# A change to a kernel

A Trainium2 kernel in raw Bass. Each change is traced through the code before it is run; then its result is given, and at the end why.

## The inputs

From the reference program:

~~~python
kernel_name = 'mk_dlrm_tower_d1_rec_r8_f29b60'
~~~

The reference program's inputs, by name, type and shape:

~~~text
r_dense_features: float32 [2048, 128]
ids: int32 [2048, 26]
tbl_0: float32 [1000, 128]
tbl_1: float32 [125000, 128]
tbl_2: float32 [12500, 128]
tbl_3: float32 [1250, 128]
tbl_4: float32 [12500, 128]
tbl_5: float32 [1000, 128]
tbl_6: float32 [1250, 128]
tbl_7: float32 [1000, 128]
tbl_8: float32 [1000, 128]
tbl_9: float32 [1000, 128]
tbl_10: float32 [12500, 128]
tbl_11: float32 [1000, 128]
tbl_12: float32 [1250, 128]
tbl_13: float32 [1250, 128]
tbl_14: float32 [1250, 128]
tbl_15: float32 [1000, 128]
tbl_16: float32 [1000, 128]
tbl_17: float32 [12500, 128]
tbl_18: float32 [1250, 128]
tbl_19: float32 [1250, 128]
tbl_20: float32 [1000, 128]
tbl_21: float32 [1000, 128]
tbl_22: float32 [1250, 128]
tbl_23: float32 [1000, 128]
tbl_24: float32 [1250, 128]
tbl_25: float32 [12500, 128]
W_top1: float32 [607, 512]
b_top1: float32 [512]
W_top2: float32 [512, 256]
b_top2: float32 [256]
W_top3: float32 [256, 1]
~~~

## The kernel

This version passes the check below.

~~~python
from contextlib import ExitStack
import numpy as np
import concourse.bass as bass
from concourse import mybir
F32 = mybir.dt.float32
F32R = mybir.dt.float32r
F16 = mybir.dt.float16
I32 = mybir.dt.int32
ALU = mybir.AluOpType
ACT = mybir.ActivationFunctionType
P = 128
TABLES = 26
N = TABLES + 1
B = 2048
HOT_ROWS = 1000
HOT = 8
ROWS = [1000, 125000, 12500, 1250, 12500, 1000, 1250, 1000, 1000, 1000, 12500, 1000, 1250, 1250, 1250, 1000, 1000,
        12500, 1250, 1250, 1000, 1000, 1250, 1000, 1250, 12500]
HOT_TABLES = [f for f in range(TABLES) if ROWS[f] == HOT_ROWS][:HOT]
GATHERED_TABLES = [f for f in range(TABLES) if f not in HOT_TABLES]
GATHERED = len(GATHERED_TABLES)
FEATURES = [0] + [1 + f for f in GATHERED_TABLES + HOT_TABLES]
HOT_FEATURE = 1 + GATHERED
HOT_P = 125
HOT_STEPS = HOT_ROWS // HOT_P
HALF_STEPS = HOT_STEPS // 2
LOOKUPS = 2 * HOT
TILE_COUNT = B // P
GROUP = 256
GROUPS = B // GROUP
TILES = GROUP // P
SLOTS = 2 * TILES
HALF = N // 2
UNITS = HALF + 1
CHUNKS = 3
UNIT_P = UNITS * N // CHUNKS
H1, H2 = 512, 256
H1_CHUNKS, H2_CHUNKS = H1 // P, H2 // P
BLOCK = 4
BLOCK_COLS = BLOCK * N
TILE_BLOCKS = P // BLOCK
GROUP_BLOCKS = GROUP // BLOCK
BANK_BLOCKS = 512 // BLOCK_COLS
ROUND_BLOCKS = BANK_BLOCKS
TILE_ROUNDS = TILE_BLOCKS // ROUND_BLOCKS
ROUNDS = TILES * TILE_ROUNDS
PER_BANK = 4
TILE_BANKS = -(-HOT_FEATURE // PER_BANK)
TRANSPOSE_USES = TILES * TILE_BANKS
MLP_USES = H1_CHUNKS + H2_CHUNKS + 1
STEPS = [
    "B0 G0 Q0 G1 H0 G2 H1 Q1 H2 G3 H3 Q2 G4 H4 S0 Q3 W0 G5 H5 W1 M0 G6 W2 M1 G7 M2 Q4 M3 H6 M4 M5".split(),
    "G0 M6 H7 G1 Q0 H8 G2 H9 Q1 G3 H10 G4 H11 Q2 G5 H12 W3 Q3 G6 H13 W4 H14 G7 Q4 H15".split(),
]
LAST_STEPS = [
    "G0 G1 G2 G3 G4 G5 G6 G7 S0 M0 M1 M2 M3 Q0 M4 Q1 M5 Q2 M6 Q3 Q4".split(),
    "G0 G1 G2 G3 G4 G5 G6 G7".split(),
]
FIRST_STEPS = "H0 H1 H2 Q0 H3 H4 H5 Q1 H6 H7 H8 Q2 H9 H10 H11 Q3 H12 H13 Q4 H14 H15".split()
WIDE = 32
def dlrm_tower(nc, dense, ids, hot_ids, row_numbers, tables, w1_dense, w1_again, w1_units, b1, w2, b2, w3, identity, late_rows, bounce, y):
    ctx = ExitStack()
    with ctx:
        def sb(name, shape, dtype):
            return ctx.enter_context(nc.sbuf_tensor(name, shape, dtype))
        def ps(name, shape):
            return ctx.enter_context(nc.psum_tensor(name, shape, F32))
        def sem(name):
            return ctx.enter_context(nc.semaphore(name))
        identity_sb = sb("identity_sb", [P, P], F32)
        late_sb = sb("late_sb", [P, HALF], I32)
        w1d_sb = sb("w1d_sb", [P, H1], F32)
        w1u_hi = sb("w1u_hi", [UNIT_P, CHUNKS, H1], F32R)
        w1u_lo = sb("w1u_lo", [UNIT_P, CHUNKS, H1], F32R)
        w2_hi = sb("w2_hi", [P, H1_CHUNKS, H2], F32R)
        w2_lo = sb("w2_lo", [P, H1_CHUNKS, H2], F32R)
        w3_sb = sb("w3_sb", [P, H2_CHUNKS], F32)
        b1_sb = sb("b1_sb", [P, H1_CHUNKS], F32)
        b2_sb = sb("b2_sb", [P, H2_CHUNKS], F32)
        ids_sb = sb("ids_sb", [P, SLOTS, TABLES], I32)
        rows = sb("rows", [P, TILES, HOT_FEATURE, P], F32)
        hot_ids_sb = sb("hot_ids_sb", [P, B], F16)
        selector = sb("selector", [P, HOT], F16)
        row_numbers_sb = sb("row_numbers_sb", [HOT_P, HOT_STEPS], F32)
        table_hi = sb("table_hi", [HOT_P, HOT, HOT_STEPS, P], F32R)
        table_lo = sb("table_lo", [HOT_P, HOT, HOT_STEPS, P], F32R)
        one_hot = sb("one_hot", [HOT_P, 2, HALF_STEPS, GROUP], F32R)
        embed_t = sb("embed_t", [P, SLOTS, P, WIDE], F32)
        units = sb("units", [P, 2, UNITS, GROUP_BLOCKS], F32)
        packed_hi = sb("packed_hi", [UNIT_P, CHUNKS, GROUP], F32R)
        packed_lo = sb("packed_lo", [UNIT_P, CHUNKS, GROUP], F32R)
        hidden1_hi = sb("hidden1_hi", [P, H1_CHUNKS, GROUP], F32R)
        hidden1_lo = sb("hidden1_lo", [P, H1_CHUNKS, GROUP], F32R)
        scratch = sb("scratch", [P, 4, GROUP], F32)
        y_sb = sb("y_sb", [P, TILE_COUNT], F32)
        packed_raw = scratch[0:UNIT_P, 0:CHUNKS, :]
        hidden1_raw = scratch[:, 0:2, :]
        hidden2 = scratch[:, 2:4, :]
        y_rows = scratch[0:TILE_COUNT, 0, 0:P]
        raw_tables = []
        for k in range(HOT):
            place = embed_t[0:HOT_P, TILES:SLOTS].rearrange("p t b f -> p (t b f)")
            at = place[:, k * HOT_STEPS * P:(k + 1) * HOT_STEPS * P]
            raw_tables.append(at.rearrange("p (j d) -> p j d", d=P))
        landing = [scratch[:, 0:2, :].rearrange("p c b -> p (c b)"), scratch[:, 2:4, :].rearrange("p c b -> p (c b)"),
                   units[:, 1].rearrange("p k q -> p (k q)")[:, 0:H1]]
        w1a_sb = landing[2]
        transpose_ps = ps("transpose_ps", [P, 2, PER_BANK, P])
        gram_ps = ps("gram_ps", [P, 2, 512])
        hot_ids_ps = ps("hot_ids_ps", [P, 512])
        hot_ps = ps("hot_ps", [P, 512])
        mlp_ps = ps("mlp_ps", [P, 2, 512])
        weights_loaded = sem("weights_loaded")
        pieces_loaded = sem("pieces_loaded")
        const_loaded = sem("const_loaded")
        ids_loaded = [sem(f"ids_loaded{i}") for i in range(SLOTS)]
        gathered = [[sem(f"gathered{i}_{u}") for u in range(TILE_BANKS)] for i in range(TILES)]
        dense_loaded = [sem(f"dense_loaded{i}") for i in range(TILES)]
        raw_loaded = [sem(f"raw_loaded{k}") for k in range(HOT)]
        hi_split = sem("hi_split")
        lo_split = sem("lo_split")
        hot_ids_zeroed = sem("hot_ids_zeroed")
        hot_ids_loaded = sem("hot_ids_loaded")
        selector_ready = sem("selector_ready")
        hot_ids_ready = sem("hot_ids_ready")
        one_hot_ready = sem("one_hot_ready")
        hot_ready = sem("hot_ready")
        hot_copied = sem("hot_copied")
        padding_zeroed = sem("padding_zeroed")
        weights_hi = sem("weights_hi")
        weights_lo = sem("weights_lo")
        w1_summed = sem("w1_summed")
        gathers_begun = sem("gathers_begun")
        rounds_begun = sem("rounds_begun")
        transposed = sem("transposed")
        embed_copied = sem("embed_copied")
        gram_ready = sem("gram_ready")
        late_copied = sem("late_copied")
        early_copied = sem("early_copied")
        units_stored = sem("units_stored")
        units_packed = sem("units_packed")
        units_hi = sem("units_hi")
        units_lo = sem("units_lo")
        hidden1_split = sem("hidden1_split")
        mlp_ready = sem("mlp_ready")
        mlp_copied = sem("mlp_copied")
        y_stored = sem("y_stored")
        pieces = [(landing[c][0:UNIT_P], w1u_hi[:, c, :], w1u_lo[:, c, :]) for c in range(CHUNKS)]
        pieces.append((scratch[:, :, :], w2_hi[:, :, :], w2_lo[:, :, :]))
        def features(u):
            return range(PER_BANK * u, min(HOT_FEATURE, PER_BANK * (u + 1)))
        def gathers(u):
            return [f for f in features(u) if f > 0]
        def gram_slot(i):
            return gram_ps[:, i % 2, 0:BANK_BLOCKS * BLOCK_COLS].rearrange("p (q s m) -> p q s m", s=BLOCK, m=N)
        def unit_slot(buf, s, r, first, last):
            at = units[32 * s:32 * s + 32, buf, first:last, r * ROUND_BLOCKS:(r + 1) * ROUND_BLOCKS]
            return at.rearrange("p k q -> p q k")
        block = ctx.enter_context(nc.Block())
        @block.sync
        def _(sp):
            def load_ids(t, slot):
                sp.dma_start(ids_sb[:, slot, :], ids[bass.ds(t * P, P), :]).then_inc(ids_loaded[slot], 16)
            def load_dense(t, t2):
                sp.dma_start(rows[:, t2, 0, :], dense[bass.ds(t * P, P), :]).then_inc(dense_loaded[t2], 16)
            def load_hot_table(k):
                sp.dma_start(raw_tables[k], tables[HOT_TABLES[k]].rearrange("(p j) d -> p j d", p=HOT_P)).then_inc(
                    raw_loaded[k], 16)
            def pack(g, buf):
                sp.wait_ge(early_copied, ROUNDS * (g + 1))
                for s in range(BLOCK):
                    sp.dma_start(bounce.rearrange("(n k) (s q) -> s n k q", n=N, s=BLOCK)[s],
                                 units[32 * s:32 * s + N, buf, :, :]).then_inc(units_stored, 16)
                sp.wait_ge(units_stored, 16 * BLOCK * (g + 1))
                sp.dma_start(packed_raw, bounce.rearrange("(p c) b -> p c b", c=CHUNKS)).then_inc(units_packed, 16)
            def group(g, buf, loads=(True, True)):
                for t2 in range(TILES):
                    if loads[0]:
                        sp.wait_ge(transposed, TRANSPOSE_USES * g + TILE_BANKS * (t2 + 1))
                        load_dense(TILES * (g + 1) + t2, t2)
                    if loads[1]:
                        load_ids(TILES * (g + 2) + t2, buf * TILES + t2)
                pack(g, buf)
            load_ids(0, 0)
            sp.dma_start(identity_sb[:, :], identity).then_inc(const_loaded, 16)
            sp.dma_start(row_numbers_sb[:, :], row_numbers).then_inc(const_loaded, 16)
            load_hot_table(0)
            load_hot_table(1)
            for slot in range(1, SLOTS):
                load_ids(slot, slot)
            for t2 in range(TILES):
                load_dense(t2, t2)
            sp.dma_start(late_sb[:, :], late_rows).then_inc(const_loaded, 16)
            for k in range(2, HOT):
                load_hot_table(k)
            for c in range(CHUNKS):
                sp.dma_start(pieces[c][0], w1_units.rearrange("(p c) h -> c p h", c=CHUNKS)[c]).then_inc(pieces_loaded, 16)
            sp.dma_start(w1d_sb[:, :], w1_dense).then_inc(weights_loaded, 16)
            sp.dma_start(b1_sb[:, :], b1).then_inc(weights_loaded, 16)
            sp.dma_start(b2_sb[:, :], b2).then_inc(weights_loaded, 16)
            sp.dma_start(w3_sb[:, :], w3).then_inc(weights_loaded, 16)
            sp.wait_ge(weights_lo, CHUNKS)
            sp.dma_start(scratch[:, :, :], w2.rearrange("(c p) h -> p c h", p=P)).then_inc(weights_loaded, 16)
            sp.dma_start(w1a_sb, w1_again).then_inc(weights_loaded, 16)
            with sp.Fori(0, GROUPS // 2 - 1) as i:
                group(2 * i, 0)
                group(2 * i + 1, 1)
            group(GROUPS - 2, 0, loads=(True, False))
            group(GROUPS - 1, 1, loads=(False, False))
            sp.wait_ge(mlp_copied, MLP_USES * GROUPS + 2)
            sp.dma_start(y.rearrange("(t p) c -> t (p c)", p=P), y_rows).then_inc(y_stored, 16)
            sp.wait_ge(y_stored, 16)
        @block.gpsimd
        def _(pool):
            def gather(i, slot, first):
                t2 = slot % TILES
                pool.wait_ge(ids_loaded[slot], 16 * (i + 1))
                if not first:
                    pool.sem_inc(gathers_begun, 1)
                for u in range(TILE_BANKS):
                    if not first:
                        pool.wait_ge(transposed, TILE_BANKS * (SLOTS * i + slot - TILES) + u + 1)
                        pool.sem_inc(gathers_begun, 1)
                    for f in gathers(u):
                        table = GATHERED_TABLES[f - 1]
                        nc.gpsimd.indirect_dma_start(
                            rows[:, t2, f, :], None, tables[table],
                            bass.IndirectOffsetOnAxis(ids_sb[:, slot, table:table + 1], 0)).then_inc(gathered[t2][u], 16)
            pool.wait_ge(hot_ids_zeroed, 1)
            nc.gpsimd.dma_start(hot_ids_sb[0:HOT, :], hot_ids).then_inc(hot_ids_loaded, 16)
            for slot in range(SLOTS):
                gather(0, slot, slot < TILES)
            with pool.Fori(1, TILE_COUNT // SLOTS) as i:
                for slot in range(SLOTS):
                    gather(i, slot, False)
        def next_tile(g, buf, t2):
            return (g, buf, 1) if t2 == 0 else (g + 1, 1 - buf, 0)
        @block.scalar
        def _(act):
            def embed_copy(g, buf, t2, u):
                use = t2 * TILE_BANKS + u
                act.wait_ge(transposed, TRANSPOSE_USES * g + use + 1)
                f = features(u)
                out = embed_t[:, buf * TILES + t2, :, f[0]:f[-1] + 1].rearrange("p b n -> p n b")
                nc.scalar.copy(out, transpose_ps[:, use % 2, 0:len(f), :]).then_inc(embed_copied, 1)
            def mlp_copy(g, buf, m):
                act.wait_ge(mlp_ready, MLP_USES * g + m + 1)
                src = mlp_ps[:, m % 2, 0:GROUP]
                if m < H1_CHUNKS:
                    if m >= 2:
                        act.wait_ge(hidden1_split, H1_CHUNKS * g + m - 1)
                    nc.scalar.activation(hidden1_raw[:, m % 2, :], src, ACT.Relu, bias=b1_sb[:, m:m + 1])
                    nc.scalar.activation(hidden1_hi[:, m, :], src, ACT.Relu, bias=b1_sb[:, m:m + 1]).then_inc(mlp_copied, 1)
                elif m < H1_CHUNKS + H2_CHUNKS:
                    c = m - H1_CHUNKS
                    nc.scalar.activation(hidden2[:, c, :].rearrange("p (q s) -> p s q", s=BLOCK),
                                         src.rearrange("p (s q) -> p s q", s=BLOCK),
                                         ACT.Relu, bias=b2_sb[:, c:c + 1]).then_inc(mlp_copied, 1)
                else:
                    nc.scalar.copy(y_sb[:, bass.ds(g * TILES, TILES)], src[:, 0:TILES]).then_inc(mlp_copied, 1)
            def units_upper(g):
                act.wait_ge(units_packed, 16 * (g + 1))
                nc.scalar.copy(packed_hi[:, :, :], packed_raw).then_inc(units_hi, 1)
            def late_columns(g, buf, r):
                act.wait_ge(gram_ready, ROUNDS * g + r + 1)
                for s in range(BLOCK):
                    last = nc.scalar.copy(unit_slot(buf, s, r, 0, UNITS), gram_slot(r)[32 * s:32 * s + 32, :, s, HALF:N])
                last.then_inc(late_copied, 1)
            def hot_copy(g, k, buf):
                act.wait_ge(hot_ready, LOOKUPS * g + 2 * (k + 1))
                out = embed_t[:, buf * TILES:(buf + 1) * TILES, :, HOT_FEATURE + k]
                nc.scalar.copy(out, hot_ps[:, 0:GROUP].rearrange("p (t b) -> p t b", t=TILES)).then_inc(hot_copied, 1)
            def group(g, buf, steps, mlp_before=True):
                for t2 in range(TILES):
                    for step, n in [(x[0], int(x[1:])) for x in steps[t2]]:
                        if step == "G":
                            late_columns(g, buf, t2 * TILE_ROUNDS + n)
                        elif step == "Q":
                            embed_copy(*next_tile(g, buf, t2), n)
                        elif step == "H" and n % 2 == 1:
                            hot_copy(g + 1, n // 2, 1 - buf)
                        elif step == "S" and mlp_before:
                            units_upper(g - 1)
                        elif step == "M" and mlp_before:
                            mlp_copy(g - 1, 1 - buf, n)
                        elif step == "W" and not mlp_before and n < len(pieces):
                            weights_upper(n)
            act.sem_inc(mlp_copied, 1)
            def split_hi(k):
                act.wait_ge(raw_loaded[k], 16)
                nc.scalar.copy(table_hi[:, k], raw_tables[k]).then_inc(hi_split, 1)
            def weights_upper(n):
                if n < CHUNKS:
                    act.wait_ge(pieces_loaded, 16 * CHUNKS)
                else:
                    act.wait_ge(weights_loaded, 16 * 6)
                loaded, hi, _ = pieces[n]
                nc.scalar.copy(hi, loaded).then_inc(weights_hi, 1)
            split_hi(0)
            for step, n in [(x[0], int(x[1:])) for x in FIRST_STEPS]:
                if step == "H" and n % 2 == 0 and n // 2 + 1 < HOT:
                    split_hi(n // 2 + 1)
                elif step == "H" and n % 2 == 1:
                    hot_copy(0, n // 2, 0)
                elif step == "Q":
                    embed_copy(0, 0, 0, n)
            group(0, 0, STEPS, False)
            with act.Fori(0, GROUPS // 2 - 1) as i:
                group(2 * i + 1, 1, STEPS)
                group(2 * i + 2, 0, STEPS)
            group(GROUPS - 1, 1, LAST_STEPS)
            units_upper(GROUPS - 1)
            for m in range(MLP_USES):
                mlp_copy(GROUPS - 1, 1, m)
            act.wait_ge(mlp_ready, MLP_USES * GROUPS + 1)
            nc.scalar.copy(y_rows, mlp_ps[0:TILE_COUNT, 1, 0:P]).then_inc(mlp_copied, 1)
        @block.vector
        def _(dve):
            def early_columns(g, buf, r):
                dve.wait_ge(late_copied, ROUNDS * g + r + 1)
                dve.sem_inc(rounds_begun, 1)
                for s in range(BLOCK):
                    rows_taken = late_sb[32 * s:32 * s + 32, None, :].to_broadcast([32, BANK_BLOCKS, HALF])
                    last = nc.vector.copy_predicated(unit_slot(buf, s, r, 1, UNITS), rows_taken,
                                                     gram_slot(r)[32 * s:32 * s + 32, :, s, 0:HALF])
                last.then_inc(early_copied, 1)
            def make_one_hot(g, n, first=False):
                k, half = n // 2, n % 2
                if not first:
                    dve.wait_ge(hot_ready, LOOKUPS * g + n - 1)
                if half == 0:
                    dve.wait_ge(hot_ids_ready, HOT * g + k + 1)
                steps = slice(half * HALF_STEPS, (half + 1) * HALF_STEPS)
                ids_over = hot_ids_ps[0:HOT_P, None, 0:GROUP].to_broadcast([HOT_P, HALF_STEPS, GROUP])
                numbers_over = row_numbers_sb[:, steps, None].to_broadcast([HOT_P, HALF_STEPS, GROUP])
                nc.vector.tensor_tensor(one_hot[:, half], ids_over, numbers_over, ALU.is_equal).then_inc(one_hot_ready, 1)
            def lower(whole, hi, lo):
                return nc.vector.tensor_tensor(lo, whole, hi.bitcast(F32), ALU.subtract)
            def split_lo(k):
                dve.wait_ge(hi_split, k + 1)
                lower(raw_tables[k], table_hi[:, k], table_lo[:, k]).then_inc(lo_split, 1)
            def units_lower(g):
                dve.wait_ge(units_hi, g + 1)
                lower(packed_raw, packed_hi[:, :, :], packed_lo[:, :, :]).then_inc(units_lo, 1)
            def hidden1_lower(g, m):
                dve.wait_ge(mlp_copied, MLP_USES * g + m + 2)
                lower(hidden1_raw[:, m % 2, :], hidden1_hi[:, m, :], hidden1_lo[:, m, :]).then_inc(hidden1_split, 1)
            def group(g, buf, steps, mlp_before=True):
                for t2 in range(TILES):
                    for step, n in [(x[0], int(x[1:])) for x in steps[t2]]:
                        if step == "G":
                            early_columns(g, buf, t2 * TILE_ROUNDS + n)
                        elif step == "B":
                            make_one_hot(g + 1, 0)
                            make_one_hot(g + 1, 1)
                        elif step == "H" and n + 2 < LOOKUPS:
                            make_one_hot(g + 1, n + 2)
                        elif step == "S" and mlp_before:
                            units_lower(g - 1)
                        elif step == "M" and mlp_before and n < H1_CHUNKS:
                            hidden1_lower(g - 1, n)
                        elif step == "W" and not mlp_before and n < len(pieces):
                            dve.wait_ge(weights_hi, n + 1)
                            lower(*pieces[n]).then_inc(weights_lo, 1)
                        elif step == "W" and not mlp_before and n == len(pieces):
                            dve.wait_ge(weights_loaded, 16 * 6)
                            nc.vector.tensor_tensor(w1d_sb[:, :], w1d_sb[:, :], w1a_sb, ALU.add).then_inc(w1_summed, 1)
            nc.vector.memset(hot_ids_sb[:, :], 0.0).then_inc(hot_ids_zeroed, 1)
            dve.wait_ge(const_loaded, 16 * 3)
            nc.vector.tensor_copy(selector[:, :], identity_sb[:, 0:HOT]).then_inc(selector_ready, 1)
            make_one_hot(0, 0, first=True)
            split_lo(0)
            make_one_hot(0, 1, first=True)
            for step, n in [(x[0], int(x[1:])) for x in FIRST_STEPS]:
                if step == "H" and n % 2 == 0 and n // 2 + 1 < HOT:
                    split_lo(n // 2 + 1)
                if step == "H" and n + 2 < LOOKUPS:
                    make_one_hot(0, n + 2)
            dve.wait_ge(lo_split, HOT)
            for slot in range(SLOTS):
                last = nc.vector.memset(embed_t[:, slot, :, N:WIDE], 0.0)
            last.then_inc(padding_zeroed, 1)
            group(0, 0, STEPS, False)
            with dve.Fori(0, GROUPS // 2 - 1) as i:
                group(2 * i + 1, 1, STEPS)
                group(2 * i + 2, 0, STEPS)
            group(GROUPS - 1, 1, LAST_STEPS)
            units_lower(GROUPS - 1)
            for m in range(H1_CHUNKS):
                hidden1_lower(GROUPS - 1, m)
        @block.tensor
        def _(pe):
            def transposes(g, buf, t2, u, first=False):
                use = t2 * TILE_BANKS + u
                if u == 0:
                    pe.wait_ge(dense_loaded[t2], 16 * (g + 1))
                pe.wait_ge(gathered[t2][u], 16 * len(gathers(u)) * (g + 1))
                if not (first and use < 2):
                    pe.wait_ge(embed_copied, TRANSPOSE_USES * g + use - 1)
                for i, f in enumerate(features(u)):
                    last = nc.tensor.transpose(transpose_ps[:, use % 2, i, :], rows[:, t2, f, :], identity_sb[:, :])
                last.then_inc(transposed, 1)
            def broadcast_ids(g, k):
                nc.tensor.matmul(hot_ids_ps[0:HOT_P, 0:GROUP], selector[:, k:k + 1].to_broadcast([P, HOT_P]),
                                 hot_ids_sb[:, bass.ds(g * GROUP, GROUP)],
                                 start=True, stop=True).then_inc(hot_ids_ready, 1)
            def look_up(g, n, first=False):
                k, half = n // 2, n % 2
                pe.wait_ge(one_hot_ready, LOOKUPS * g + n + 1)
                if half == 0 and first:
                    pe.wait_ge(lo_split, k + 1)
                if half == 0 and not (first and k == 0):
                    pe.wait_ge(hot_copied, HOT * g + k)
                for j in range(HALF_STEPS):
                    step = half * HALF_STEPS + j
                    for table in (table_hi, table_lo):
                        last = nc.tensor.matmul(hot_ps[:, 0:GROUP], table[:, k, step, :], one_hot[:, half, j, :],
                                                start=(step == 0 and table is table_hi),
                                                stop=(step == HOT_STEPS - 1 and table is table_lo))
                last.then_inc(hot_ready, 1)
                if half == 0 and k + 1 < HOT:
                    pe.wait_ge(one_hot_ready, LOOKUPS * g + n + 2)
                    broadcast_ids(g, k + 1)
            def gram(g, buf, t2, n, first):
                r = t2 * TILE_ROUNDS + n
                if n == 0:
                    done = (t2 + 1) * TILE_BANKS
                    pe.wait_ge(embed_copied, TRANSPOSE_USES * g + done)
                    pe.wait_ge(hot_copied, HOT * (g + 1))
                if not (first and r < 2):
                    pe.wait_ge(early_copied, ROUNDS * g + r - 1)
                slot = buf * TILES + t2
                for i in range(ROUND_BLOCKS):
                    b = n * ROUND_BLOCKS + i
                    last = nc.tensor.matmul(gram_ps[:, r % 2, i * BLOCK_COLS:(i + 1) * BLOCK_COLS],
                                            embed_t[:, slot, b * BLOCK:(b + 1) * BLOCK, :],
                                            embed_t[:, slot, b * BLOCK:(b + 1) * BLOCK, 0:N],
                                            start=True, stop=True)
                last.then_inc(gram_ready, 1)
            def dense_columns(buf):
                whole = embed_t[:, buf * TILES:(buf + 1) * TILES, :, 0]
                return whole.rearrange("p t (q s) -> p s t q", s=BLOCK)
            def three_products(out, w, x, start, stop):
                nc.tensor.matmul(out, w[0], x[0], start=start, stop=False)
                nc.tensor.matmul(out, w[0], x[1], start=False, stop=False)
                return nc.tensor.matmul(out, w[1], x[0], start=False, stop=stop)
            def mlp(g, buf, m):
                out = mlp_ps[:, m % 2, 0:GROUP]
                need = H1_CHUNKS + H2_CHUNKS if m == H1_CHUNKS + H2_CHUNKS else max(m - 1, 0)
                pe.wait_ge(mlp_copied, MLP_USES * g + need + 1)
                if m < H1_CHUNKS:
                    h = slice(m * P, (m + 1) * P)
                    nc.tensor.matmul(out, w1d_sb[:, h], dense_columns(buf), start=True, stop=False)
                    if m == 0:
                        pe.wait_ge(units_lo, g + 1)
                    for c in range(CHUNKS):
                        last = three_products(out, (w1u_hi[:, c, h], w1u_lo[:, c, h]),
                                              (packed_hi[:, c, :], packed_lo[:, c, :]), False, c == CHUNKS - 1)
                elif m < H1_CHUNKS + H2_CHUNKS:
                    if m == H1_CHUNKS:
                        pe.wait_ge(hidden1_split, H1_CHUNKS * (g + 1))
                    h = slice((m - H1_CHUNKS) * P, (m - H1_CHUNKS + 1) * P)
                    for c in range(H1_CHUNKS):
                        last = three_products(out, (w2_hi[:, c, h], w2_lo[:, c, h]),
                                              (hidden1_hi[:, c, :], hidden1_lo[:, c, :]), c == 0, c == H1_CHUNKS - 1)
                else:
                    for t in range(TILES):
                        for c in range(H2_CHUNKS):
                            last = nc.tensor.matmul(out[:, t:t + 1], hidden2[:, c, t * P:(t + 1) * P], w3_sb[:, c:c + 1],
                                                    start=(c == 0), stop=(c == H2_CHUNKS - 1))
                last.then_inc(mlp_ready, 1)
            def group(g, buf, steps, first=False):
                for t2 in range(TILES):
                    for step, n in [(x[0], int(x[1:])) for x in steps[t2]]:
                        if step == "G":
                            gram(g, buf, t2, n, first)
                        elif step == "Q":
                            transposes(*next_tile(g, buf, t2), n)
                        elif step == "B":
                            broadcast_ids(g + 1, 0)
                        elif step == "H":
                            look_up(g + 1, n)
                        elif step == "M" and not first:
                            mlp(g - 1, 1 - buf, n)
            pe.wait_ge(const_loaded, 16 * 3)
            pe.wait_ge(selector_ready, 1)
            pe.wait_ge(hot_ids_loaded, 16)
            broadcast_ids(0, 0)
            for step, n in [(x[0], int(x[1:])) for x in FIRST_STEPS]:
                if step == "H":
                    look_up(0, n, first=True)
                else:
                    transposes(0, 0, 0, n, first=True)
            pe.wait_ge(padding_zeroed, 1)
            group(0, 0, STEPS, first=True)
            pe.wait_ge(w1_summed, 1)
            pe.wait_ge(weights_loaded, 16 * 6)
            pe.wait_ge(weights_lo, len(pieces))
            with pe.Fori(0, GROUPS // 2 - 1) as i:
                group(2 * i + 1, 1, STEPS)
                group(2 * i + 2, 0, STEPS)
            group(GROUPS - 1, 1, LAST_STEPS)
            for m in range(MLP_USES):
                mlp(GROUPS - 1, 1, m)
            pe.wait_ge(mlp_copied, MLP_USES * GROUPS + 1)
            nc.tensor.transpose(mlp_ps[0:TILE_COUNT, 1, 0:P], y_sb[:, :], identity_sb[:, :]).then_inc(mlp_ready, 1)
def unit_rows():
    def pair(i, j):
        i, j = min(i, j), max(i, j)
        return P + i * N - i * (i + 1) // 2 + (j - i - 1)
    seen, rows = set(), -np.ones((N, UNITS), int)
    for k in range(UNITS):
        for n in range(N):
            m = k - 1 if k and k <= n < k + HALF else HALF + k
            row = pair(FEATURES[n], FEATURES[m]) if n != m else -1
            if row not in seen | {-1}:
                seen.add(row)
                rows[n, k] = row
    assert len(seen) == N * (N - 1) // 2
    return rows.reshape(-1)
def by_partition(x):
    return np.ascontiguousarray(x.reshape(-1, P).T)
def kernel(**inputs):
    import concourse.bacc as bacc
    from concourse.bass_utils import run_bass_kernel_spmd
    a = {name: np.asarray(x) for name, x in inputs.items()}
    pairs = P + N * (N - 1) // 2
    w1 = a["W_top1"]
    where = unit_rows()
    w1_units = np.zeros((UNITS * N, H1), w1.dtype)
    w1_units[where >= 0] = w1[where[where >= 0]]
    late = np.zeros((BLOCK, 32, HALF), np.int32)
    for k in range(1, UNITS):
        late[:, k:k + HALF, k - 1] = 1
    given = {
        "dense": a["r_dense_features"], "ids": a["ids"], "hot_ids": np.ascontiguousarray(a["ids"].T[HOT_TABLES]),
        "row_numbers": np.arange(HOT_ROWS, dtype=np.float32).reshape(HOT_P, HOT_STEPS),
        **{f"table{f}": a[f"tbl_{f}"] for f in range(TABLES)},
        "w1_dense": np.ascontiguousarray(w1[0:P]), "w1_again": np.ascontiguousarray(w1[pairs:]), "w1_units": w1_units,
        "b1": by_partition(a["b_top1"]), "w2": a["W_top2"], "b2": by_partition(a["b_top2"]), "w3": by_partition(a["W_top3"]),
        "identity": np.eye(P, dtype=np.float32), "late_rows": late.reshape(P, HALF),
    }
    nc = bacc.Bacc("TRN2", target_bir_lowering=False, num_devices=1)
    aps = {n: nc.dram_tensor(n, x.shape, mybir.dt.from_np(x.dtype), kind="ExternalInput").ap() for n, x in given.items()}
    y = nc.dram_tensor("y", (B, 1), F32, kind="ExternalOutput").ap()
    bounce = nc.dram_tensor("bounce", (UNITS * N, GROUP), F32, kind="Internal").ap()
    tables = [aps.pop(f"table{f}") for f in range(TABLES)]
    dlrm_tower(nc, tables=tables, bounce=bounce, y=y, **aps)
    result = run_bass_kernel_spmd(nc, [given], core_ids=[0])
    return result.results[0]["y"]
~~~

## The check

Each version is built for the chip and then run in the instruction-level simulator with its race detector on. The run must end, and the outputs must be finite and agree with the reference within bounds. A version can fail by a data race, a semaphore race, a deadlock, NaN or inf, wrong values, a read of memory that it has not written, or a refusal by the build. The simulator fills memory that was never written with NaN and refuses most reads of bytes that still belong to an earlier tile.

## Change 1, to the kernel above

~~~diff
--- before.py
+++ after.py
@@ -49,12 +49,12 @@
 TRANSPOSE_USES = TILES * TILE_BANKS
 MLP_USES = H1_CHUNKS + H2_CHUNKS + 1
 STEPS = [
-    "B0 G0 Q0 G1 H0 G2 H1 Q1 H2 G3 H3 Q2 G4 H4 S0 Q3 W0 G5 H5 W1 M0 G6 W2 M1 G7 M2 Q4 M3 H6 M4 M5".split(),
-    "G0 M6 H7 G1 Q0 H8 G2 H9 Q1 G3 H10 G4 H11 Q2 G5 H12 W3 Q3 G6 H13 W4 H14 G7 Q4 H15".split(),
+    "B0 G0 Q0 G1 H0 G2 Q1 H1 G3 Q2 H2 G4 H3 Q3 G5 H4 S0 W0 Q4 G6 H5 M0 W1 G7 M1 H6 W2 M2 M3 H7".split(),
+    "G0 M4 G1 M5 Q0 G2 H8 M6 G3 H9 Q1 G4 H10 W5 Q2 H11 G5 H12 Q3 G6 H13 W3 Q4 H14 H15 G7 W4".split(),
 ]
 LAST_STEPS = [
-    "G0 G1 G2 G3 G4 G5 G6 G7 S0 M0 M1 M2 M3 Q0 M4 Q1 M5 Q2 M6 Q3 Q4".split(),
-    "G0 G1 G2 G3 G4 G5 G6 G7".split(),
+    "G0 Q0 G1 Q1 G2 Q2 G3 Q3 G4 Q4 G5 G6 G7".split(),
+    "G0 G1 G2 G3 G4 G5 G6 G7 S0 M0 M1 M2 M3 M4 M5 M6".split(),
 ]
 FIRST_STEPS = "H0 H1 H2 Q0 H3 H4 H5 Q1 H6 H7 H8 Q2 H9 H10 H11 Q3 H12 H13 Q4 H14 H15".split()
 WIDE = 32
@@ -95,6 +95,7 @@
         y_sb = sb("y_sb", [P, TILE_COUNT], F32)
         packed_raw = scratch[0:UNIT_P, 0:CHUNKS, :]
         hidden1_raw = scratch[:, 0:2, :]
+        last_packed_raw = rows[0:UNIT_P, 0, 0:2 * CHUNKS, :].rearrange("p (c x) d -> p c (x d)", c=CHUNKS)
         hidden2 = scratch[:, 2:4, :]
         y_rows = scratch[0:TILE_COUNT, 0, 0:P]
         raw_tables = []
@@ -113,6 +114,7 @@
         weights_loaded = sem("weights_loaded")
         pieces_loaded = sem("pieces_loaded")
         const_loaded = sem("const_loaded")
+        late_loaded = sem("late_loaded")
         ids_loaded = [sem(f"ids_loaded{i}") for i in range(SLOTS)]
         gathered = [[sem(f"gathered{i}_{u}") for u in range(TILE_BANKS)] for i in range(TILES)]
         dense_loaded = [sem(f"dense_loaded{i}") for i in range(TILES)]
@@ -166,21 +168,21 @@
             def load_hot_table(k):
                 sp.dma_start(raw_tables[k], tables[HOT_TABLES[k]].rearrange("(p j) d -> p j d", p=HOT_P)).then_inc(
                     raw_loaded[k], 16)
-            def pack(g, buf):
+            def pack(g, buf, landing):
                 sp.wait_ge(early_copied, ROUNDS * (g + 1))
                 for s in range(BLOCK):
                     sp.dma_start(bounce.rearrange("(n k) (s q) -> s n k q", n=N, s=BLOCK)[s],
                                  units[32 * s:32 * s + N, buf, :, :]).then_inc(units_stored, 16)
                 sp.wait_ge(units_stored, 16 * BLOCK * (g + 1))
-                sp.dma_start(packed_raw, bounce.rearrange("(p c) b -> p c b", c=CHUNKS)).then_inc(units_packed, 16)
-            def group(g, buf, loads=(True, True)):
+                sp.dma_start(landing, bounce.rearrange("(p c) b -> p c b", c=CHUNKS)).then_inc(units_packed, 16)
+            def group(g, buf, loads=(True, True), landing=packed_raw):
                 for t2 in range(TILES):
                     if loads[0]:
                         sp.wait_ge(transposed, TRANSPOSE_USES * g + TILE_BANKS * (t2 + 1))
                         load_dense(TILES * (g + 1) + t2, t2)
                     if loads[1]:
                         load_ids(TILES * (g + 2) + t2, buf * TILES + t2)
-                pack(g, buf)
+                pack(g, buf, landing)
             load_ids(0, 0)
             sp.dma_start(identity_sb[:, :], identity).then_inc(const_loaded, 16)
             sp.dma_start(row_numbers_sb[:, :], row_numbers).then_inc(const_loaded, 16)
@@ -190,7 +192,7 @@
                 load_ids(slot, slot)
             for t2 in range(TILES):
                 load_dense(t2, t2)
-            sp.dma_start(late_sb[:, :], late_rows).then_inc(const_loaded, 16)
+            sp.dma_start(late_sb[:, :], late_rows).then_inc(late_loaded, 16)
             for k in range(2, HOT):
                 load_hot_table(k)
             for c in range(CHUNKS):
@@ -206,7 +208,7 @@
                 group(2 * i, 0)
                 group(2 * i + 1, 1)
             group(GROUPS - 2, 0, loads=(True, False))
-            group(GROUPS - 1, 1, loads=(False, False))
+            group(GROUPS - 1, 1, loads=(False, False), landing=last_packed_raw)
             sp.wait_ge(mlp_copied, MLP_USES * GROUPS + 2)
             sp.dma_start(y.rearrange("(t p) c -> t (p c)", p=P), y_rows).then_inc(y_stored, 16)
             sp.wait_ge(y_stored, 16)
@@ -258,9 +260,9 @@
                                          ACT.Relu, bias=b2_sb[:, c:c + 1]).then_inc(mlp_copied, 1)
                 else:
                     nc.scalar.copy(y_sb[:, bass.ds(g * TILES, TILES)], src[:, 0:TILES]).then_inc(mlp_copied, 1)
-            def units_upper(g):
+            def units_upper(g, landing=packed_raw):
                 act.wait_ge(units_packed, 16 * (g + 1))
-                nc.scalar.copy(packed_hi[:, :, :], packed_raw).then_inc(units_hi, 1)
+                nc.scalar.copy(packed_hi[:, :, :], landing).then_inc(units_hi, 1)
             def late_columns(g, buf, r):
                 act.wait_ge(gram_ready, ROUNDS * g + r + 1)
                 for s in range(BLOCK):
@@ -309,7 +311,7 @@
                 group(2 * i + 1, 1, STEPS)
                 group(2 * i + 2, 0, STEPS)
             group(GROUPS - 1, 1, LAST_STEPS)
-            units_upper(GROUPS - 1)
+            units_upper(GROUPS - 1, last_packed_raw)
             for m in range(MLP_USES):
                 mlp_copy(GROUPS - 1, 1, m)
             act.wait_ge(mlp_ready, MLP_USES * GROUPS + 1)
@@ -324,6 +326,8 @@
                     last = nc.vector.copy_predicated(unit_slot(buf, s, r, 1, UNITS), rows_taken,
                                                      gram_slot(r)[32 * s:32 * s + 32, :, s, 0:HALF])
                 last.then_inc(early_copied, 1)
+            def zero_padding(first_slot):
+                nc.vector.memset(embed_t[:, first_slot:first_slot + 2, :, N:WIDE], 0.0).then_inc(padding_zeroed, 1)
             def make_one_hot(g, n, first=False):
                 k, half = n // 2, n % 2
                 if not first:
@@ -339,9 +343,9 @@
             def split_lo(k):
                 dve.wait_ge(hi_split, k + 1)
                 lower(raw_tables[k], table_hi[:, k], table_lo[:, k]).then_inc(lo_split, 1)
-            def units_lower(g):
+            def units_lower(g, landing=packed_raw):
                 dve.wait_ge(units_hi, g + 1)
-                lower(packed_raw, packed_hi[:, :, :], packed_lo[:, :, :]).then_inc(units_lo, 1)
+                lower(landing, packed_hi[:, :, :], packed_lo[:, :, :]).then_inc(units_lo, 1)
             def hidden1_lower(g, m):
                 dve.wait_ge(mlp_copied, MLP_USES * g + m + 2)
                 lower(hidden1_raw[:, m % 2, :], hidden1_hi[:, m, :], hidden1_lo[:, m, :]).then_inc(hidden1_split, 1)
@@ -365,8 +369,12 @@
                         elif step == "W" and not mlp_before and n == len(pieces):
                             dve.wait_ge(weights_loaded, 16 * 6)
                             nc.vector.tensor_tensor(w1d_sb[:, :], w1d_sb[:, :], w1a_sb, ALU.add).then_inc(w1_summed, 1)
+                        elif step == "W" and not mlp_before:
+                            dve.wait_ge(lo_split, HOT)
+                            zero_padding(TILES)
             nc.vector.memset(hot_ids_sb[:, :], 0.0).then_inc(hot_ids_zeroed, 1)
-            dve.wait_ge(const_loaded, 16 * 3)
+            zero_padding(0)
+            dve.wait_ge(const_loaded, 16 * 2)
             nc.vector.tensor_copy(selector[:, :], identity_sb[:, 0:HOT]).then_inc(selector_ready, 1)
             make_one_hot(0, 0, first=True)
             split_lo(0)
@@ -376,16 +384,13 @@
                     split_lo(n // 2 + 1)
                 if step == "H" and n + 2 < LOOKUPS:
                     make_one_hot(0, n + 2)
-            dve.wait_ge(lo_split, HOT)
-            for slot in range(SLOTS):
-                last = nc.vector.memset(embed_t[:, slot, :, N:WIDE], 0.0)
-            last.then_inc(padding_zeroed, 1)
+            dve.wait_ge(late_loaded, 16)
             group(0, 0, STEPS, False)
             with dve.Fori(0, GROUPS // 2 - 1) as i:
                 group(2 * i + 1, 1, STEPS)
                 group(2 * i + 2, 0, STEPS)
             group(GROUPS - 1, 1, LAST_STEPS)
-            units_lower(GROUPS - 1)
+            units_lower(GROUPS - 1, last_packed_raw)
             for m in range(H1_CHUNKS):
                 hidden1_lower(GROUPS - 1, m)
         @block.tensor
@@ -482,7 +487,7 @@
                             look_up(g + 1, n)
                         elif step == "M" and not first:
                             mlp(g - 1, 1 - buf, n)
-            pe.wait_ge(const_loaded, 16 * 3)
+            pe.wait_ge(const_loaded, 16 * 2)
             pe.wait_ge(selector_ready, 1)
             pe.wait_ge(hot_ids_loaded, 16)
             broadcast_ids(0, 0)
@@ -495,6 +500,7 @@
             group(0, 0, STEPS, first=True)
             pe.wait_ge(w1_summed, 1)
             pe.wait_ge(weights_loaded, 16 * 6)
+            pe.wait_ge(padding_zeroed, 2)
             pe.wait_ge(weights_lo, len(pieces))
             with pe.Fori(0, GROUPS // 2 - 1) as i:
                 group(2 * i + 1, 1, STEPS)
~~~

### Trace

**Step 1. The hunks in order.**
- `STEPS` and `LAST_STEPS` are reordered. A `W5` step appears, and in the last group `S0` and `M0`–`M6` follow `G7` of the second list.
- `last_packed_raw` is a new view of `rows[0:126, 0, 0:6, :]`.
- A new semaphore `late_loaded` takes the `late_sb` load, so `const_loaded` counts two loads.
- `pack` takes a `landing`. The last group passes `last_packed_raw`.
- `units_upper` and `units_lower` take a `landing`.
- `zero_padding(first_slot)` replaces the four memsets. Slots 0–1 are zeroed at the start and slots 2–3 at `W5`. PE waits for 2 before its loop.

**Step 2. Constants.** `const_loaded` gets increments from `identity_sb` and `row_numbers_sb` only, so 32 is its full total, and both waits are `16 * 2`. Only `copy_predicated` reads `late_sb`, and `dve.wait_ge(late_loaded, 16)` stands before `group(0, ...)`. Closed.

**Step 3. Padding.** `raw_tables` fill `embed_t` slots 2–3: 8 × 8 × 128 = 8192 words, equal to 2 × 128 × 32. Does a memset damage them? `zero_padding(0)` touches slots 0–1 only. `zero_padding(2)` follows `dve.wait_ge(lo_split, HOT)`, and each `lo_split` follows its `hi_split`, so both readers are done. Group 0's grams read slots 0–1 after `padding_zeroed` 1. Group 1's read slots 2–3 after `pe.wait_ge(padding_zeroed, 2)`. ACT's `hot_copy(1, ...)` writes columns 19–26, and the memset covers 27–31, so the bytes are disjoint. The operand is a 4-byte pattern with three free dims on VectorE in SBUF, which is legal.

**Step 4. Weight steps.** The order is W0 W1 W2 W5 W3 W4. ACT skips 4 and 5 by `n < len(pieces)`. On DVE, W5 misses the first two branches and reaches the new one. SP's `weights_lo` ≥ 3 is met by W2 in the first list, and the w2 load into `scratch` follows. W3 reads `scratch` before `G7` of group 0, so `pack(0)`, which waits for `early_copied` 8, comes after both readers.

W4 now stands after `G7` and reads `w1a_sb`, which lies in `units` buffer 1. Can ACT's group 1 overwrite it first? ACT's first write there needs `gram_ready` 9, and PE passes `pe.wait_ge(w1_summed, 1)` before that gram. Closed.

**Step 5. Waiting cycles.** All three engines walk the same lists. PE's M0 waits for `units_lo` from S0, which stands earlier. M4 waits for `hidden1_split`, whose last increment is at M3, earlier. M6 needs six `mlp_copied`, all earlier. `make_one_hot(g+1, n+2)` at Hn waits for look-up n. PE's G waits for the round two before. In `LAST_STEPS`, Q0–Q4 of the first list come before the second list's `G0`, which waits for 80 `embed_copied`. SP's group 6 ends without needing group 7. No cycle appears.

**Step 6. Scratch in a middle trip, group g.** `pack(g)` writes `packed_raw` after `early_copied` reaches 8(g+1). In `STEPS`, S0, M0–M3 and M4–M6 all precede `G7` of the second list, on ACT and DVE as on PE. Hence `hidden1_raw` and `hidden2` of group g−1 are no longer in use. `dense_columns` is read by M0–M3 in the first list, before the second list's Q steps rewrite that buffer. Ordered.

**Step 7. The new landing.** 6 × 128 = 768 = 3 × 256 words on 126 partitions, so the shapes agree. Is tile slot 0 of `rows` free? Tile 14, the last in slot 0, is transposed in group 6's second list. PE waited for its dense load and gathers there. Those transposes precede every gram of group 7, and `pack(7)` waits for `early_copied` 64. Nothing is loaded into slot 0 afterwards. ACT reads the landing after `units_packed`, DVE after `units_hi`. Closed.

**Step 8. Bounce between trips.** There is one `bounce` tensor in DRAM. `pack(6)` ends with a DMA that reads it into `packed_raw`, with `.then_inc(units_packed, 16)`. SP never waits on `units_packed`. What keeps `pack(7)`'s four writes of `bounce` behind that read?

SP's next wait is `sp.wait_ge(early_copied, ROUNDS * (g + 1))` with g = 7, that is 64; `loads=(False, False)` removes the others. In a middle trip the chain is this: ACT's `units_upper(g-1)` at S0 waits for `units_packed` 16g, and the later rounds G6 and G7 of that list carry it to `early_copied`. In the earlier `LAST_STEPS`, S0 closed the first list, ahead of eight rounds.

Now the last group runs all sixteen rounds first, and S0 is the first step after the final `G7`. On ACT, the copies before `early_copied` 64 wait only on `gram_ready` and `transposed`. On DVE they wait on `late_copied`. On PE, M0 of group 6 with its `units_lo` wait also stands after `G7`. No engine has observed `units_packed` 112 when `early_copied` reaches 64.

**Step 9. Can the queue order it?** Both DMAs are issued by SP. The Trainium skill's DMA page says nothing orders DMAs across the 16 engines, and that the ordering an author has is the completion semaphore. Within one queue of one engine an earlier descriptor has finished reading when a later one completes. However, the write is laid out as [27, 14, 64] and the read as [126, 3, 256], so the same DRAM bytes need not be handled by the same engine. The read of group 6 and the write of group 7 are therefore unordered on `bounce`. In time the read was issued sixteen rounds earlier, so the values would probably be right; a detector looks at order.

**Step 10. A companion.** `units_packed` can now have `pack(6)` and `pack(7)` outstanding together, with ACT's wait for 112 unpassed. Increments of the second could count towards 112. This is a semaphore race from the same lost edge, but its increments come after the `bounce` writes.

**Step 11. The tail.** `units_upper(7)` rewrites `packed_hi` after ACT's M6 of group 6, which waited for PE's `mlp_ready`. `y_rows` is written after the final transpose. Both hold.

**Step 12. Weighing.** Step 8 holds on every schedule as a missing order, and the `bounce` write comes ahead of the semaphore fault of step 10. The forecast is a data race on `bounce` between `pack(6)`'s read and `pack(7)`'s writes. The remaining doubt is whether the detector treats DMAs of one issuing queue as ordered.

Verdict before the run: it fails with a data race (chance of passing: 24 in 100).

### Result

The version failed with a data race.

~~~text
RaceCondition: Single-core race (core 0)
WRITE(bounce) without proper synchronization with prior op READ(bounce) that updates units_packed to 112, but this WRITE only waited on units_packed >= 96. Both are SDMA packets (numbered per (queue, engine) ring, over the whole run, in the order their producers registered them): prior is packets on HWDGE queue of SP (qSPDynamicHW) engines 0,1,2,3,4,5,6,7,8,9,10,11,12,13 (#86 on engine 0); current is packets on HWDGE queue of SP (qSPDynamicHW) engines 0,1,2,3,4,5,6,7,8 (#87 on engine 0): the two DMAs spray these bytes over their engines differently (or the simulator does not know which engine  [cut]
Prior Instruction I-206 :  SP DMACopy wait:S[units_stored]>=448 out=[dt.float32@scratch_set:[[1024, 126], [1, 768]]] in=[dt.float32@bounce_set:[[768, 126], [1, 768]]] queue=qSPDynamicHW mode=Copy oob_is_err=True cce_op=AluOpType.bypass single_packet=False ant_dge_precooked=True  update:S[units_packed]+=16
Current Instruction I-208 :  SP DMACopy wait:S[early_copied]>=128 out=[dt.float32@bounce_set:[[256, 378], [1, 1], [1, 64]]] in=[dt.float32@units_set+896:[[1792, 27], [64, 14], [1, 64]]] queue=qSPDynamicHW mode=Copy oob_is_err=True cce_op=AluOpType.bypass single_packet=False ant_dge_precooked=False  update:S[units_stored]+=16
~~~

## Trying a fix

Step 8 found it: I-206 is `pack(6)`'s read of `bounce`, updating `units_packed` to 112; I-208 is `pack(7)`'s write, whose `early_copied` wait for 128 carries only 96. SP must observe 112 before those writes, which also orders step 10's increments.

~~~diff
--- before.py
+++ after.py
@@ -209,4 +209,5 @@
                 group(2 * i + 1, 1)
             group(GROUPS - 2, 0, loads=(True, False))
+            sp.wait_ge(units_packed, 16 * (GROUPS - 1))
             group(GROUPS - 1, 1, loads=(False, False), landing=last_packed_raw)
             sp.wait_ge(mlp_copied, MLP_USES * GROUPS + 2)
~~~

Seven packs give `units_packed` 7 × 16 = 112, all issued before the new wait, so it ends and needs nothing from group 7. Every write and increment of `pack(7)` then follows `pack(6)`'s finished read, and ACT's later wait for 112 is safe. Earlier packs keep their order through S0 in the first list. The remaining risk is a hidden fault in the reordered tail or the `rows` landing; the traced waits cover both, so passing is likely. Chance of passing: 90 in 100.

The patched version passed the check.

The run confirms the cure: `bounce` is now ordered and no fault hidden behind it showed in the tail; it was not run on a chip. The wait adds only the missing edge. SP now waits for group 6's read first, and its next work, group 7's stores, needs that read finished anyway. `sp.wait_ge(units_packed, 16 * g)` inside `pack` would be another place, untested.

## Why change 1 failed

By the Trainium skill's DMA page, nothing orders DMAs across engines; only a completion semaphore does. SP itself never waited on the read. Before the change, `S0` stood in the first of the `LAST_STEPS` lists, so ACT passed that wait before the second list's eight rounds, whose counts carried it to SP. On a chip the order is missing too, but SP issues the read ahead of the write, so whether data would change is unclear.

The trace in hindsight. The forecast was right. Step 8 decided it: right pair, tensor and lost chain. The result settles step 12's doubt: the detector does not order these two DMAs of one queue.

`ROUNDS` is 2 × 8 = 16, so four steps miscount:
- Step 4: "`early_copied` 8" is 16, and "`gram_ready` 9" is 17.
- Step 6: "8(g+1)" is 16(g+1).
- Step 7: "`early_copied` 64" is 128.
- Step 8: "that is 64" and the later "`early_copied` 64" and "reaches 64" are 128. Also "S0 closed the first list" is false: `S0` followed that list's `G7`, with `M0` to `M6` and `Q0` to `Q4` behind it.

Step 9's "issued sixteen rounds earlier" does not follow either: SP issues the read only after `early_copied` 112 and four completed stores, and group 7's rounds wait for neither the stores nor the read, so they may already be running.

None changes a finding. No run reported step 10's semaphore race. The patched version lacks it, as SP observes 112 before group 7's DMAs, so their increments come after the ones that ACT's wait counts.

To carry over. When a consumer step is moved later in a schedule, check which producer relied on it for order: here SP's reuse of a DRAM buffer was held back only by `S0` standing before the last rounds.
